# A change to a kernel

A Trainium2 kernel in Tile. Each change is traced through the code before it is run; then its result is given, and at the end why.

## The inputs

From the reference program:

~~~python
kernel_name = 'mk_seq_preln_d1_jaxref_r4_85541d'
_drawn_inputs = setup_inputs
def setup_inputs(seed: int=0):
    np.random.seed(seed)
    _w = jnp.asarray
    def _L0_attn_setup():
        import jax, jax.numpy as jnp
        import numpy as np
        B, T, D, H = (64, 128, 256, 256)
        key = jax.random.key(seed)
        k1, k2, k3 = jax.random.split(key, 3)
        scale = 0.02
        return {'x': jax.random.normal(k1, (B, T, D), dtype=jnp.float32), 'Wi': jax.random.normal(k2, (H, D), dtype=jnp.float32) * scale, 'bi': jnp.zeros((H,), dtype=jnp.float32), 'Wh': jax.random.normal(k3, (H, H), dtype=jnp.float32) * scale, 'bh': jnp.zeros((H,), dtype=jnp.float32)}
    _L0_attn_in = _L0_attn_setup()
    def _L0_ffn_setup():
        import jax, jax.numpy as jnp
        import numpy as np
        B, T, D = (4, 512, 256)
        H, DH, E, SEL = (8, 64, 5, 2)
        def _topk_mask(logits, k):
            _, idx = jax.lax.top_k(logits, k)
            return jnp.sum(jax.nn.one_hot(idx, logits.shape[-1], dtype=logits.dtype), axis=-2)
        key = jax.random.key(seed)
        ks = jax.random.split(key, 7)
        s = 0.02
        x = jax.random.normal(ks[0], (B, T, D), dtype=jnp.float32)
        Wq = jax.random.normal(ks[1], (D, H * DH), dtype=jnp.float32) * s
        Wk = jax.random.normal(ks[2], (D, H * DH), dtype=jnp.float32) * s
        Ws = jax.random.normal(ks[3], (D, H * E), dtype=jnp.float32) * s
        Wd = jax.random.normal(ks[4], (D, H * E), dtype=jnp.float32) * s
        Wv = jax.random.normal(ks[5], (E, D, DH), dtype=jnp.float32) * s
        Wo = jax.random.normal(ks[6], (E, DH, D), dtype=jnp.float32) * s
        return {'x': x, 'Wq': Wq, 'Wk': Wk, 'Ws': Ws, 'Wd': Wd, 'Wv': Wv, 'Wo': Wo}
    _L0_ffn_in = _L0_ffn_setup()
    _d = {'L0_attn_x': _L0_attn_in['x'], 'L0_attn_Wi': _L0_attn_in['Wi'], 'L0_attn_bi': _L0_attn_in['bi'], 'L0_attn_Wh': _L0_attn_in['Wh'], 'L0_attn_bh': _L0_attn_in['bh'], 'L0_ffn_Wq': _L0_ffn_in['Wq'], 'L0_ffn_Wk': _L0_ffn_in['Wk'], 'L0_ffn_Ws': _L0_ffn_in['Ws'], 'L0_ffn_Wd': _L0_ffn_in['Wd'], 'L0_ffn_Wv': _L0_ffn_in['Wv'], 'L0_ffn_Wo': _L0_ffn_in['Wo']}
    _x0 = _d['L0_attn_x']
    _d['L0_attn_x'] = jax.random.normal(jax.random.fold_in(jax.random.key(seed), 1), (2, 2048, 256), dtype=_x0.dtype)
    del _x0
    return _d
def setup_inputs(seed=0):
    import zlib
    import numpy as np
    out = dict(_drawn_inputs(seed))
    spreads = {'L0_attn_bi': (0.0, 0.1), 'L0_attn_bh': (0.0, 0.1)}
    factors = {'L0_ffn_Wq': 8.0,
     'L0_ffn_Wk': 8.0,
     'L0_ffn_Ws': 7.448,
     'L0_ffn_Wd': 5.795,
     'L0_ffn_Wv': 2.752,
     'L0_ffn_Wo': 2.773}
    for name, (base, spread) in spreads.items():
        noise = np.random.default_rng([zlib.crc32(name.encode()), seed]).standard_normal(out[name].shape)
        drawn = base * np.exp(spread * noise) if base else spread * noise
        out[name] = jnp.asarray(drawn.astype(out[name].dtype))
    for name, factor in factors.items():
        out[name] = (out[name] * factor).astype(out[name].dtype)
    return out
~~~

## The kernel

This version passes the check below.

~~~python
from contextlib import ExitStack
import concourse.bass as bass
import concourse.tile as tile
from concourse import mybir
from concourse.masks import make_identity
from concourse._compat import with_exitstack
F32 = mybir.dt.float32
I32 = mybir.dt.int32
AF = mybir.ActivationFunctionType
ALU = mybir.AluOpType
AX = mybir.AxisListType
P = 128
EPS = 1e-5
PSUM = bass.MemoryType.PSUM
@with_exitstack
def rnn_then_switchhead_kernel(
    ctx: ExitStack,
    tc: tile.TileContext,
    x: bass.AP,
    WiT: bass.AP,
    bi: bass.AP,
    WhT: bass.AP,
    bh: bass.AP,
    Wq: bass.AP,
    Wk: bass.AP,
    Ws: bass.AP,
    Wd: bass.AP,
    Wv: bass.AP,
    Wo: bass.AP,
    out: bass.AP,
):
    nc = tc.nc
    B, T, D = x.shape
    E, _, DH = Wv.shape
    H = Wq.shape[1] // DH
    KC = D // P
    NCH = T // P
    NP = H // 2
    QB = 512
    NQ = T // QB
    QS = QB // P
    ED = E * DH
    HE = H * E
    SCALE = float(DH) ** -0.5
    const = ctx.enter_context(tc.tile_pool(name="const", bufs=1))
    keep = ctx.enter_context(tc.tile_pool(name="keep", bufs=1))
    rw = ctx.enter_context(ExitStack())
    rconst = rw.enter_context(tc.tile_pool(name="rconst", bufs=1))
    xt = []
    for c in range(NCH):
        t = rconst.tile([P, B, D], F32, tag=f"x{c}", name=f"x{c}")
        xt.append(t)
    dram = ctx.enter_context(tc.tile_pool(name="dram", bufs=1, space=bass.MemoryType.DRAM))
    x1d = dram.tile([NCH, P, B, D], F32, name="x1d")
    xvd = dram.tile([B, NCH // 4, P, 4, DH, E], F32, name="xvd")
    def load_x(c):
        nc.sync.dma_start(
            out=xt[c], in_=x.rearrange("b (n s) d -> s n b d", s=NCH)[c]
        )
    load_x(0)
    wi = rconst.tile([P, KC, D], F32, name="wi")
    wh = rconst.tile([P, KC, D], F32, name="wh")
    bias = rconst.tile([P, 2, KC], F32, name="bias")
    bsum = rconst.tile([P, KC], F32, name="bsum")
    nc.scalar.dma_start(out=wi, in_=WiT.rearrange("(c p) h -> p c h", p=P))
    nc.scalar.dma_start(out=wh, in_=WhT.rearrange("(c p) h -> p c h", p=P))
    with nc.allow_non_contiguous_dma(reason="two columns of biases"):
        nc.scalar.dma_start(out=bias[:, 0, :], in_=bi.rearrange("(c p) -> p c", p=P))
        nc.scalar.dma_start(out=bias[:, 1, :], in_=bh.rearrange("(c p) -> p c", p=P))
    nc.vector.tensor_tensor(bsum, bias[:, 0, :], bias[:, 1, :], ALU.add)
    ident = const.tile([P, P], F32, name="ident")
    make_identity(nc, ident)
    for c in range(1, NCH):
        load_x(c)
    wsd = const.tile([P, KC, 2 * HE], F32, name="wsd")
    nc.scalar.dma_start(out=wsd[:, :, 0:HE], in_=Ws.rearrange("(c p) g -> p c g", p=P))
    nc.scalar.dma_start(out=wsd[:, :, HE:], in_=Wd.rearrange("(c p) g -> p c g", p=P))
    wq = const.tile([P, KC, H * DH], F32, name="wq")
    wk = const.tile([P, KC, H * DH], F32, name="wk")
    wv = const.tile([P, KC, E, DH], F32, name="wv")
    wo = const.tile([P, (ED + P - 1) // P, D], F32, name="wo")
    nc.sync.dma_start(out=wq, in_=Wq.rearrange("(c p) h -> p c h", p=P))
    nc.sync.dma_start(out=wk, in_=Wk.rearrange("(c p) h -> p c h", p=P))
    for kc in range(KC):
        nc.sync.dma_start(
            out=wv[:, kc], in_=Wv[:, kc * P : (kc + 1) * P, :].rearrange("e p k -> p e k")
        )
    wo_rows = Wo.rearrange("e k d -> (e k) d")
    o_chunks = [(i, min(P, ED - i)) for i in range(0, ED, P)]
    for i, (r0, n) in enumerate(o_chunks):
        nc.sync.dma_start(out=wo[0:n, i, :], in_=wo_rows[r0 : r0 + n, :])
    fold = const.tile([P, DH], F32, name="fold")
    nc.vector.tensor_tensor(fold, ident[:, 0:DH], ident[:, DH:P], ALU.add)
    ones32 = const.tile([P, 32], F32, name="ones32")
    nc.vector.memset(ones32, 1.0)
    lower = const.tile([P, E, E], F32, name="lower")
    nc.vector.memset(lower, 0.0)
    for e in range(1, E):
        nc.vector.memset(lower[:, e, 0:e], 1.0)
    xn2T = keep.tile([P, KC, B, T], F32, name="xn2T")
    gates_all = keep.tile([P, NCH, B, 2 * HE], F32, name="gates_all")
    gates = [gates_all[:, c] for c in range(NCH)]
    def layer_norm(pool, dst, src, nm):
        st = pool.tile([P, B, 6], F32, tag="ln_st", name=f"st{nm}")
        mv = pool.tile([P, B, 2], F32, tag="ln_mv", name=f"mv{nm}")
        for b in range(B):
            nc.vector.bn_stats(st[:, b, :], src[:, b, :])
            nc.vector.bn_aggr(mv[:, b, :], st[:, b, :])
        v = pool.tile([P, B], F32, tag="ln_v", name=f"v{nm}")
        nc.vector.tensor_scalar(v, mv[:, :, 1], EPS, None, ALU.add)
        half = pool.tile([P, B], I32, tag="ln_i", name=f"i{nm}")
        nc.vector.tensor_scalar(half, v.bitcast(I32), 1, None, ALU.logical_shift_right)
        y = pool.tile([P, B], I32, tag="ln_y", name=f"y{nm}")
        nc.vector.tensor_scalar(y, half, -1.0, float(0x5F3759DF), ALU.mult, ALU.add)
        y = y.bitcast(F32)
        for n in range(4):
            a = pool.tile([P, B], F32, tag="ln_a", name=f"a{nm}_{n}")
            nc.vector.scalar_tensor_tensor(a, y, -0.5, y, ALU.mult, ALU.mult)
            h = pool.tile([P, B], F32, tag="ln_h", name=f"h{nm}_{n}")
            nc.vector.tensor_tensor(h, a, v, ALU.mult)
            z = pool.tile([P, B], F32, tag="ln_z", name=f"z{nm}_{n}")
            nc.vector.scalar_tensor_tensor(z, h, 1.5, y, ALU.add, ALU.mult)
            y = z
        for b in range(B):
            nc.vector.tensor_scalar(
                dst[:, b, :],
                src[:, b, :],
                mv[:, b, 0:1],
                y[:, b : b + 1],
                ALU.subtract,
                ALU.mult,
            )
    S = NCH
    NS = P
    rst = rw.enter_context(tc.tile_pool(name="rst", bufs=1))
    xi = rst.tile([P, KC, S, B, NS], F32, name="xi")
    hs = rst.tile([P, KC, S, B, NS], F32, name="hs")
    ends = rst.tile([P, KC, B, NS + 1], F32, name="ends")
    ones = rst.tile([P, 1], F32, name="ones")
    nc.vector.memset(ends, 0.0)
    nc.vector.memset(ones, 1.0)
    with tc.tile_pool(name="prep", bufs=2) as pp, tc.tile_pool(
        name="lna", bufs=3
    ) as lnp, tc.tile_pool(name="ps_xi", bufs=4, space=PSUM) as ps_xi, tc.tile_pool(
        name="ps_t", bufs=2, space=PSUM
    ) as ps_t:
        for c in range(NCH):
            xn = pp.tile([P, B, D], F32, tag="xn", name=f"xn{c}")
            layer_norm(lnp, xn, xt[c], f"a{c}")
            tp = ps_t.tile([P, KC, B, P], F32, tag="tp", name=f"tpa{c}")
            for kc in range(KC):
                for b in range(B):
                    nc.tensor.transpose(
                        tp[:, kc, b, :], xn[:, b, kc * P : (kc + 1) * P], ident
                    )
            xnT = pp.tile([P, KC, B, P], F32, tag="xnT", name=f"xnT{c}")
            nc.vector.tensor_copy(xnT, tp)
            for mc in range(KC):
                px = ps_xi.tile([P, B, P], F32, tag="px", name=f"px{c}_{mc}")
                for kc in range(KC):
                    nc.tensor.matmul(
                        px.rearrange("p b n -> p (b n)"),
                        lhsT=wi[:, kc, mc * P : (mc + 1) * P],
                        rhs=xnT[:, kc].rearrange("p b n -> p (b n)"),
                        start=kc == 0,
                        stop=kc == KC - 1,
                    )
                nc.scalar.activation(
                    xi[:, mc, c], px, AF.Identity, bias=bsum[:, mc : mc + 1]
                )
    TOL = 4 * 2.0**-23
    with tc.tile_pool(name="step", bufs=3) as sp, tc.tile_pool(
        name="ps_h", bufs=1, space=PSUM
    ) as ps_h, tc.tile_pool(name="ps_c", bufs=1, space=PSUM) as ps_c:
        def run(nm, from_zero, keep_states):
            prev = None if from_zero else (lambda kc, b: ends[:, kc, b, 0:NS])
            for s in range(S):
                dst = {}
                if keep_states:
                    h = hs[:, :, s]
                elif s == S - 1:
                    h = ends[:, :, :, 1:]
                else:
                    h = sp.tile([P, KC, B, NS], F32, tag="h", name=f"h{nm}_{s}")
                for b in range(B):
                    if prev is None:
                        for mc in range(KC):
                            nc.scalar.activation(h[:, mc, b, :], xi[:, mc, s, b, :], AF.Tanh)
                        continue
                    ph = [
                        ps_h.tile([P, NS], F32, tag=f"ph{b}_{mc}", name=f"ph{nm}_{s}_{b}_{mc}")
                        for mc in range(KC)
                    ]
                    pre = sp.tile([P, KC, NS], F32, tag=f"pre{b}", name=f"pre{nm}_{s}_{b}")
                    for mc in range(KC):
                        for kc in range(KC):
                            nc.tensor.matmul(
                                ph[mc],
                                lhsT=wh[:, kc, mc * P : (mc + 1) * P],
                                rhs=prev(kc, b),
                                start=kc == 0,
                                stop=kc == KC - 1,
                            )
                        nc.vector.tensor_tensor(
                            pre[:, mc, :], ph[mc], xi[:, mc, s, b, :], ALU.add
                        )
                        nc.scalar.activation(h[:, mc, b, :], pre[:, mc, :], AF.Tanh)
                prev = lambda kc, b, h=h: h[:, kc, b, :]
        run("a", True, False)
        run("b", False, True)
        N = KC * B * NS
        off = sp.tile([P, KC, B, NS], F32, tag="off", bufs=1, name="off")
        nc.vector.tensor_tensor(off, hs[:, :, S - 1], ends[:, :, :, 1:], ALU.subtract)
        good = sp.tile([P, KC, B, NS], F32, tag="good", bufs=1, name="good")
        nc.vector.tensor_scalar(good, off, TOL, None, ALU.is_le)
        nc.vector.scalar_tensor_tensor(good, off, -TOL, good, ALU.is_ge, ALU.mult)
        count = sp.tile([P, 1], F32, tag="count", bufs=1, name="count")
        nc.vector.tensor_reduce(count, good.rearrange("p c b n -> p (c b n)"), AX.X, ALU.add)
        pc = ps_c.tile([1, 1], F32, tag="pc", name="pc")
        nc.tensor.matmul(pc, lhsT=count, rhs=ones, start=True, stop=True)
        again = sp.tile([1, 1], I32, tag="again", bufs=1, name="again")
        nc.vector.tensor_scalar(again, pc, float(P * N) - 0.5, None, ALU.is_lt)
        flag = nc.values_load(again[0:1, 0:1], min_val=0, max_val=1)
        with tc.If(flag > 0):
            with tc.For_i(0, NS - 2, 1):
                nc.vector.tensor_copy(ends[:, :, :, 1:], hs[:, :, S - 1])
                run("c", False, True)
    with tc.tile_pool(name="rnn", bufs=2) as rp, tc.tile_pool(
        name="ln", bufs=3
    ) as lnp, tc.tile_pool(name="ps_tb", bufs=2, space=PSUM) as ps_t, tc.tile_pool(
        name="ps_g", bufs=2, space=PSUM
    ) as ps_g:
        def after(c):
            x1 = xt[c]
            xn = rp.tile([P, B, D], F32, tag="xn2", name=f"xn2_{c}")
            gl = rp.tile([P, B, 2 * HE], F32, tag="gl", name=f"gl{c}")
            def residual():
                tp = ps_t.tile([P, B, KC, P], F32, tag="tp", name=f"tpb{c}")
                for b in range(B):
                    for kc in range(KC):
                        nc.tensor.transpose(
                            tp[:, b, kc, :],
                            hs[:, kc, c, b, :],
                            ident,
                        )
                nc.vector.tensor_tensor(
                    x1, x1, tp.rearrange("p b c d -> p b (c d)"), ALU.add
                )
                nc.sync.dma_start(out=x1d[c], in_=x1)
            def norm():
                layer_norm(lnp, xn, x1, f"b{c}")
            def turn():
                tp = ps_t.tile([P, KC, B, P], F32, tag="tp", name=f"tpc{c}")
                for kc in range(KC):
                    for b in range(B):
                        nc.tensor.transpose(
                            tp[:, kc, b, :], xn[:, b, kc * P : (kc + 1) * P], ident
                        )
                nc.vector.tensor_copy(xn2T[:, :, :, c * P : (c + 1) * P], tp)
            def logits():
                pg = ps_g.tile([P, B, 2 * HE], F32, tag="pg", name=f"pg{c}")
                for b in range(B):
                    for kc in range(KC):
                        nc.tensor.matmul(
                            pg[:, b, :],
                            lhsT=xn2T[:, kc, b, c * P : (c + 1) * P],
                            rhs=wsd[:, kc, :],
                            start=kc == 0,
                            stop=kc == KC - 1,
                        )
                nc.vector.tensor_copy(gl, pg)
            def choose():
                G = B * 2 * H
                g = gl.rearrange("p b (h e) -> p (b h) e", e=E)
                other = g.unsqueeze(2).to_broadcast([P, G, E, E])
                own = g.unsqueeze(3).to_broadcast([P, G, E, E])
                gt = rp.tile([P, G, E, E], F32, tag="gt", bufs=1, name=f"gt{c}")
                eq = rp.tile([P, G, E, E], F32, tag="eq", bufs=1, name=f"eq{c}")
                nc.vector.tensor_tensor(gt, other, own, ALU.is_gt)
                nc.vector.tensor_tensor(eq, other, own, ALU.is_equal)
                eqf = eq.rearrange("p g e f -> p g (e f)")
                nc.vector.tensor_tensor(
                    eqf,
                    eqf,
                    lower.rearrange("p e f -> p (e f)").unsqueeze(1).to_broadcast([P, G, E * E]),
                    ALU.mult,
                )
                nc.vector.tensor_tensor(gt, gt, eq, ALU.add)
                rank = rp.tile([P, G, E], F32, tag="rank", name=f"rank{c}")
                nc.vector.tensor_reduce(rank, gt, AX.X, ALU.add)
                nc.vector.tensor_scalar(
                    gates[c].rearrange("p b (h e) -> p (b h) e", e=E),
                    rank,
                    1.5,
                    None,
                    ALU.is_lt,
                )
                sg = rp.tile([P, B, HE], F32, tag="sg", name=f"sg{c}")
                nc.scalar.activation(sg, gl[:, :, 0:HE], AF.Sigmoid)
                nc.vector.tensor_tensor(
                    gates[c][:, :, 0:HE], gates[c][:, :, 0:HE], sg, ALU.mult
                )
            return [residual, norm, turn, logits, choose]
        for c in range(NCH):
            for f in after(c):
                f()
    rw.close()
    U_T = NCH // 4
    LAG = U_T + 2
    RING = 2 * (LAG + 1) + 2
    big = ctx.enter_context(tc.tile_pool(name="big", bufs=1))
    ap = ctx.enter_context(tc.tile_pool(name="attn", bufs=2))
    ps_s = ctx.enter_context(tc.tile_pool(name="ps_s", bufs=2, space=PSUM))
    ps_o = ctx.enter_context(tc.tile_pool(name="ps_o", bufs=1, space=PSUM))
    ps_m = ctx.enter_context(tc.tile_pool(name="ps_m", bufs=2, space=PSUM))
    def misc(shape, nm):
        return ps_m.tile(shape, F32, tag="m", name=nm)
    heads = [(b, h) for b in range(B) for h in range(H)]
    units = [(i, n) for i in range(len(heads)) for n in range(NQ)]
    NT = len(units) * U_T
    k_of, v_of, q_of, xq_of, y_of = {}, {}, {}, {}, {}
    ring, m_of, mm_of, mx_of, top_of, o_of, den_of = {}, {}, {}, {}, {}, {}, {}
    HC = NCH // 2
    def keys(i, part):
        b, h = heads[i]
        if part == 0:
            k_of[i] = ap.tile([P, HC, P], F32, tag="k", name=f"k{i}")
        pk = misc([P, HC // 2, P], f"pk{i}_{part}")
        c0 = part * HC
        xc = xn2T[:, :, b, :].rearrange("p k (c o n) -> p k c o n", o=2, n=P)
        for kc in range(KC):
            for o in range(2):
                nc.tensor.matmul(
                    pk[o * DH : (o + 1) * DH],
                    lhsT=wk[:, kc, h * DH : (h + 1) * DH],
                    rhs=xc[:, kc, c0 // 2 : (c0 + HC) // 2, o, :],
                    start=kc == 0,
                    stop=kc == KC - 1,
                )
        nc.scalar.copy(k_of[i][:, c0 // 2 : (c0 + HC) // 2, :], pk)
    def queries(i, part):
        b, h = heads[i]
        pq = misc([P, QB], f"pq{i}_{part}")
        for kc in range(KC):
            for o in range(2):
                n = 2 * part + o
                nc.tensor.matmul(
                    pq[o * DH : (o + 1) * DH, :],
                    lhsT=wq[:, kc, h * DH : (h + 1) * DH],
                    rhs=xn2T[:, kc, b, n * QB : (n + 1) * QB],
                    start=kc == 0,
                    stop=kc == KC - 1,
                )
        q = ap.tile([P, QB], F32, tag="q", name=f"q{i}_{part}")
        qs = ap.tile([P, QB], F32, tag="qs", name=f"qs{i}_{part}")
        nc.scalar.mul(q, pq, SCALE)
        nc.sync.dma_start(out=qs[0:DH, :], in_=q[DH:P, :])
        nc.sync.dma_start(out=qs[DH:P, :], in_=q[0:DH, :])
        q_of[i, 2 * part] = (q, qs)
        q_of[i, 2 * part + 1] = (qs, q)
    def experts(b, c):
        if c % 4 == 0:
            xq_of["x", b] = ap.tile([P, 4, DH, E], F32, tag="xw", bufs=1, name=f"xw{b}_{c}")
        pv = misc([P, E, DH], f"pv{b}_{c}")
        for kc in range(KC):
            nc.tensor.matmul(
                pv.rearrange("p e k -> p (e k)"),
                lhsT=xn2T[:, kc, b, c * P : (c + 1) * P],
                rhs=wv[:, kc].rearrange("p e k -> p (e k)"),
                start=kc == 0,
                stop=kc == KC - 1,
            )
        nc.scalar.copy(xq_of["x", b][:, c % 4], pv.rearrange("p e k -> p k e"))
        if c % 4 == 3:
            nc.sync.dma_start(out=xvd[b, c // 4], in_=xq_of["x", b])
    def fetch(i, part):
        xq = ap.tile([P, 4, DH, E], F32, tag="xq", bufs=1, name=f"xq{i}_{part}")
        nc.sync.dma_start(out=xq, in_=xvd[heads[i][0], part])
        xq_of[i, part] = xq
    def mix(i, part):
        b, h = heads[i]
        if part == 0:
            v_of[i] = ap.tile([P, NCH, DH], F32, tag="v", name=f"v{i}")
        w = gates_all[:, 4 * part : 4 * part + 4, b, h * E : (h + 1) * E]
        pr = ap.tile([P, 4, DH, E], F32, tag="pr", bufs=1, name=f"pr{i}_{part}")
        nc.vector.tensor_tensor(
            pr, xq_of.pop((i, part)), w.unsqueeze(2).to_broadcast([P, 4, DH, E]), ALU.mult
        )
        xq_of["p", i, part] = pr
    def mix_sum(i, part):
        pr = xq_of.pop(("p", i, part))
        nc.vector.tensor_reduce(v_of[i][:, 4 * part : 4 * part + 4, :], pr, AX.X, ALU.add)
    def scores(t):
        i, n = units[t // HC]
        c = t % HC
        ss = ps_s.tile([P, 2, QB], F32, tag="s", name=f"s{t}")
        for o in range(2):
            half = slice(o * DH, (o + 1) * DH)
            nc.tensor.matmul(
                ss[:, o, :],
                lhsT=k_of[i][half, c, :],
                rhs=q_of[i, n][o][half, :],
                start=True,
                stop=True,
            )
        return ss
    def stage(t, ss):
        p = ap.tile([P, 2, QB], F32, tag="p", bufs=RING, name=f"p{t}")
        nc.scalar.copy(p, ss)
        ring[t] = p
    def largest(t, ss):
        u, c = t // HC, t % HC
        if c == 0:
            return
        if c == 1:
            m_of[u] = ap.tile([P, 2, QB], F32, tag="mx", bufs=1, name=f"m{u}")
        nc.vector.tensor_tensor(m_of[u], ss, ring[t - 1] if c == 1 else m_of[u], ALU.max)
        if c == HC - 1:
            mm_of[u] = ap.tile([P, QB], F32, tag="mm", bufs=1, name=f"mm{u}")
            m = m_of.pop(u)
            nc.vector.tensor_tensor(mm_of[u], m[:, 0, :], m[:, 1, :], ALU.max)
    def turn_max(u):
        pm = misc([P, QS, P], f"pm{u}")
        mm = mm_of.pop(u)
        for s in range(QS):
            nc.tensor.transpose(pm[:, s, :], mm[:, s * P : (s + 1) * P], ident)
        mx_of[u] = (pm, ap.tile([P, QS], F32, tag="mq", name=f"mq{u}"))
    def reduce_max(u):
        pm, mq = mx_of[u]
        nc.vector.tensor_reduce(mq, pm, AX.X, ALU.max)
    def spread_max(u):
        _, mq = mx_of.pop(u)
        pt = misc([P, QS, P], f"pt{u}")
        for s in range(QS):
            nc.tensor.transpose(pt[:, s, :], mq[:, s : s + 1].to_broadcast([P, P]), ident)
        top_of[u] = ap.tile([P, QB], F32, tag="top", name=f"top{u}")
        nc.scalar.copy(top_of[u], pt.rearrange("p s q -> p (s q)"))
    def subtract(t):
        u, c = t // HC, t % HC
        p = ring[t]
        nc.gpsimd.tensor_tensor(
            p, p, top_of[u].unsqueeze(1).to_broadcast([P, 2, QB]), ALU.subtract
        )
    def exponential(t):
        nc.scalar.activation(ring[t], ring[t], AF.Exp)
    def products(t):
        u, c = t // HC, t % HC
        i, _ = units[u]
        if c == 0:
            o_of[u] = ps_o.tile([P, QB], F32, tag="o", name=f"o{u}")
        for o in range(2):
            nc.tensor.matmul(
                o_of[u][o * DH : (o + 1) * DH, :],
                lhsT=v_of[i][:, 2 * c + o, :],
                rhs=ring[t][:, o, :],
                start=c == 0,
                stop=c == HC - 1,
            )
    def sums(t):
        u, c = t // HC, t % HC
        if c == 0:
            den_of[u] = ps_o.tile([P, QB], F32, tag="d", name=f"d{u}")
        for g in range(4):
            nc.tensor.matmul(
                den_of[u][32 * g : 32 * (g + 1), :],
                lhsT=ones32,
                rhs=ring[t + g // 2][:, g % 2, :],
                start=c == 0,
                stop=c == HC - 2,
                tile_position=(0, 32 * g),
            )
        ring.pop(t)
        ring.pop(t + 1)
    def take(u):
        os = ap.tile([P, QB], F32, tag="os", bufs=1, name=f"os{u}")
        nc.scalar.copy(os, o_of.pop(u))
        o_of["s", u] = os
    def take_sums(u):
        ds = ap.tile([P, QB], F32, tag="ds", bufs=1, name=f"ds{u}")
        nc.scalar.copy(ds, den_of.pop(u))
        den_of["s", u] = ds
    def close(u):
        i, n = units[u]
        b, h = heads[i]
        os, ds = o_of.pop(("s", u)), den_of.pop(("s", u))
        pd = misc([P, QS, P], f"pd{u}")
        for s in range(QS):
            nc.tensor.transpose(pd[:, s, :], ds[:, s * P : (s + 1) * P], ident)
        po = misc([P, QS, DH], f"po{u}")
        for s in range(QS):
            nc.tensor.matmul(
                po[:, s, :], lhsT=os[:, s * P : (s + 1) * P], rhs=fold, start=True, stop=True
            )
        den = ap.tile([P, QS], F32, tag="den", name=f"den{u}")
        nc.vector.tensor_reduce(
            den, pd.rearrange("p s (g r) -> p s g r", r=32)[:, :, :, 0], AX.X, ALU.add
        )
        rec = ap.tile([P, QS], F32, tag="rec", name=f"rec{u}")
        nc.vector.reciprocal(rec, den)
        mask = gates_all[:, n * QS : (n + 1) * QS, b, HE + h * E : HE + (h + 1) * E]
        mr = ap.tile([P, QS, E], F32, tag="mr", name=f"mr{u}")
        nc.vector.tensor_tensor(
            mr, mask, rec.unsqueeze(2).to_broadcast([P, QS, E]), ALU.mult
        )
        if h == 0:
            y_of[b, n] = ap.tile([P, QS, E, DH], F32, tag="y", bufs=NQ, name=f"y{b}_{n}")
        y = y_of[b, n]
        pr = y if h == 0 else ap.tile([P, QS, E, DH], F32, tag="pro", bufs=1, name=f"pro{u}")
        nc.vector.tensor_tensor(
            pr,
            po.unsqueeze(2).to_broadcast([P, QS, E, DH]),
            mr.unsqueeze(3).to_broadcast([P, QS, E, DH]),
            ALU.mult,
        )
        o_of["p", u] = (y, pr)
    def gather(u):
        y, pr = o_of.pop(("p", u))
        if y is not pr:
            nc.vector.tensor_tensor(y, y, pr, ALU.add)
    yT_of = {}
    def turn_out(b, c):
        yf = y_of[b, c // QS][:, c % QS].rearrange("p e k -> p (e k)")
        py = misc([P, len(o_chunks), P], f"py{b}_{c}")
        for k, (r0, m) in enumerate(o_chunks):
            nc.tensor.transpose(py[0:m, k, :], yf[:, r0 : r0 + m], ident)
        yT = ap.tile([P, len(o_chunks), P], F32, tag="yT", bufs=1, name=f"yT{b}_{c}")
        full = sum(m == P for _, m in o_chunks)
        nc.scalar.copy(yT[:, 0:full, :], py[:, 0:full, :])
        for k, (r0, m) in enumerate(o_chunks):
            if m < P:
                nc.scalar.copy(yT[0:m, k, :], py[0:m, k, :])
        z = ap.tile([P, D], F32, tag="z", name=f"z{b}_{c}")
        nc.sync.dma_start(out=z, in_=x1d[c, :, b, :])
        yT_of[b, c] = (yT, z)
    def project_out(b, c):
        yT, z = yT_of.pop((b, c))
        pz = misc([P, D], f"pz{b}_{c}")
        for k, (r0, m) in enumerate(o_chunks):
            nc.tensor.matmul(
                pz,
                lhsT=yT[0:m, k, :],
                rhs=wo[0:m, k, :],
                start=k == 0,
                stop=k == len(o_chunks) - 1,
            )
        nc.vector.tensor_tensor(z, pz, z, ALU.add)
        nc.sync.dma_start(out=out[b].rearrange("(n s) d -> s n d", s=NCH)[c], in_=z)
    before, behind = {}, {}
    def at(table, T, f, *a):
        table.setdefault(T, []).append(lambda: f(*a))
    H_T = NQ * U_T
    for i, (b, h) in enumerate(heads):
        T0 = i * H_T
        if i > 0:
            at(before, T0 - 2 * U_T + 1, keys, i, 0)
            at(before, T0 - 2 * U_T + 3, queries, i, 0)
            at(before, T0 - U_T + 1, keys, i, 1)
        at(before, T0 + 1, queries, i, 1)
        for part in range(4):
            T = T0 + LAG - 4 * U_T + U_T * part if i > 0 else T0 + part + 1
            at(behind, T - 1, fetch, i, part)
            at(before, T, mix, i, part)
            at(before, T + 1 if i > 0 else T, mix_sum, i, part)
        if h == H - 3 and b + 1 < B:
            for c in range(NCH):
                at(behind, T0 + c, experts, b + 1, c)
    for u, (i, n) in enumerate(units):
        b, h = heads[i]
        T1 = (u + 1) * U_T
        at(before, T1, turn_max, u)
        at(before, T1, reduce_max, u)
        at(behind, T1, spread_max, u)
        at(behind, T1 + LAG, close, u)
        at(before, T1 + LAG + 1, gather, u)
        if h == H - 1:
            for s in range(QS):
                at(behind, T1 + LAG + 1 + s, turn_out, b, n * QS + s)
                at(before, T1 + LAG + 2 + s, project_out, b, n * QS + s)
    with tc.manual_schedule():
        keys(0, 0)
        queries(0, 0)
        keys(0, 1)
        for c in range(NCH):
            experts(0, c)
        for T in range(NT + LAG + U_T + 4):
            new = [t for t in (2 * T, 2 * T + 1) if T < NT]
            sub = [t for t in (2 * (T - LAG + 1), 2 * (T - LAG + 1) + 1) if 0 <= t < 2 * NT]
            old = [t for t in (2 * (T - LAG), 2 * (T - LAG) + 1) if 0 <= t < 2 * NT]
            u_old = (T - LAG) // U_T - 1
            done = (T - LAG) % U_T == 0 and 0 <= u_old < len(units)
            if done:
                take(u_old)
            if old:
                exponential(old[1])
            for t in new:
                ss = scores(t)
                stage(t, ss)
                largest(t, ss)
            if done:
                take_sums(u_old)
            for t in sub:
                subtract(t)
            for f in before.pop(T, []):
                f()
            for t in old:
                products(t)
            if old:
                sums(old[0])
            if sub:
                exponential(sub[0])
            for f in behind.pop(T, []):
                f()
        assert not before and not behind
def kernel(
    L0_attn_x,
    L0_attn_Wi,
    L0_attn_bi,
    L0_attn_Wh,
    L0_attn_bh,
    L0_ffn_Wq,
    L0_ffn_Wk,
    L0_ffn_Ws,
    L0_ffn_Wd,
    L0_ffn_Wv,
    L0_ffn_Wo,
):
    import numpy as np
    import concourse.bacc as bacc
    from concourse.bass_utils import run_bass_kernel_spmd
    ins = {
        "x": L0_attn_x,
        "WiT": np.asarray(L0_attn_Wi).T,
        "bi": L0_attn_bi,
        "WhT": np.asarray(L0_attn_Wh).T,
        "bh": L0_attn_bh,
        "Wq": L0_ffn_Wq,
        "Wk": L0_ffn_Wk,
        "Ws": L0_ffn_Ws,
        "Wd": L0_ffn_Wd,
        "Wv": L0_ffn_Wv,
        "Wo": L0_ffn_Wo,
    }
    nc = bacc.Bacc("TRN2", target_bir_lowering=False, num_devices=1)
    arrays, args = {}, []
    for name, a in ins.items():
        a = np.ascontiguousarray(a)
        arrays[f"in_{name}"] = a
        args.append(
            nc.dram_tensor(f"in_{name}", a.shape, mybir.dt.from_np(a.dtype), kind="ExternalInput").ap()
        )
    o = nc.dram_tensor("out_0", tuple(L0_attn_x.shape), F32, kind="ExternalOutput").ap()
    with tile.TileContext(nc) as tc:
        rnn_then_switchhead_kernel(tc, *args, o)
    r = run_bass_kernel_spmd(nc, [arrays], core_ids=[0])
    return r.results[0]["out_0"]
~~~

## The check

Each version is built for the chip and then run in the instruction-level simulator with its race detector on. The run must end, and the outputs must be finite and agree with the reference within bounds. A version can fail by a data race, a semaphore race, a deadlock, NaN or inf, wrong values, a read of memory that it has not written, or a refusal by the build. The simulator fills memory that was never written with NaN and refuses most reads of bytes that still belong to an earlier tile. Tile gives a tile its slot at its first write; tiles of one tag take their slots in the order in which the code first writes them, while other ready work may be reordered; a deadlock over slots is found when the kernel is built.

## Change 1, to the kernel above

~~~diff
--- before.py
+++ after.py
@@ -557,10 +557,10 @@
             at(before, T0 - U_T + 1, keys, i, 1)
         at(before, T0 + 1, queries, i, 1)
         for part in range(4):
-            T = T0 + LAG - 4 * U_T + U_T * part if i > 0 else T0 + part + 1
-            at(behind, T - 1, fetch, i, part)
-            at(before, T, mix, i, part)
-            at(before, T + 1 if i > 0 else T, mix_sum, i, part)
+            T = T0 + U_T * (part - 3) if i > 0 else T0 + part
+            at(behind if i > 0 else before, T - 1 if i > 0 else T, fetch, i, part)
+            at(behind, T, mix, i, part)
+            at(before, T + 1, mix_sum, i, part)
         if h == H - 3 and b + 1 < B:
             for c in range(NCH):
                 at(behind, T0 + c, experts, b + 1, c)
~~~

### Trace

1. The diff, hunk by hunk.
 - `T`: for i > 0 it goes from `T0 + LAG - 4*U_T + U_T*part` to `T0 + U_T*(part-3)`; for i = 0 from `part + 1` to `part`.
 - `fetch` (tag "xq", bufs=1, reads `xvd`): for i = 0 it moves into `before` at T; for i > 0 it stays in `behind` at T-1.
 - `mix` (tag "pr", bufs=1) moves from `before` to `behind` at T.
 - `mix_sum` (first write of tag "v", bufs=2) is always in `before` at T+1.
 - No shape, operand or engine changes.

2. Constants. T = 2048 gives NCH = 16, HC = 8, U_T = 4, LAG = 6, H_T = 16 and NT = 256, so T0 = 16i. Old parts ran at T0-10, -6, -2, +2. New parts run at T0-12, -8, -4, 0, with sums at T0-11, -7, -3, +1. Head 0 has sums at 1, 2, 3, 4.

3. Are values ready for `products`? Head i's first products are at T0+6, where `2 * c + o` covers chunks 0..3. The last sum is at T0+1, or at 4 for head 0. Every part is written before its read, so this closes.

4. Could "xq" be overwritten or missing? Head 0: `fetch(0,p)` is in `before` at p and `mix(0,p)` in `behind` at p. The next fetch is in `before` at p+1, after that mix. At T = 3 `behind` holds `mix(0,3)` and then `fetch(1,0)`, because the loop over i appends head 0 first. Later heads fetch at T-1 and mix at T, four steps apart. The single slot suffices.

5. Could "pr" be held too long? `mix(0,0)` is in `behind` at 0 and its sum in `before` at 1; `mix(0,1)` is in `behind` at 1. At the handover `mix_sum(0,3)` is in `before` at 4 and `mix(1,0)` in `behind` at 4. Each sum precedes the next mix, so this closes.

6. Is `xvd` written before it is fetched? `experts(0, c)` all precede the loop. For b = 1, `experts` runs at head 5, T = 80..95. The first fetch for head 8 is in `behind` at 128-13 = 115. Closed by `nc.sync.dma_start(out=xvd[b, c // 4], ...)` coming earlier.

7. Is a "v" slot free at the first write? The tile is named in `mix` at part 0, but gets its slot at the write in `mix_sum(i,0)`, T = T0-11. With bufs=2, `v_of[i]` takes the slot of `v_of[i-2]`. Head i-2 has t up to 32(i-2)+31, and `old` handles it at T = 16(i-2)+15+6 = T0-11. That is the same T.

8. By hand for i = 2: T0 = 32 and part 0 has T = 20. At T = 21 the code runs `for f in before.pop(T, [])`, hence `mix_sum(2, 0)`, and only afterwards `for t in old: products(t)` with t = 30, 31. Those are unit 3, head 0, c = 6, 7, reading `v_of[0][:, 12..15]`. Live "v" tiles at that moment are `v_of[0]`, with reads still to come, and `v_of[1]`, written at 5, 9, 13, 17. Both slots are taken, and the third tile's first write stands ahead of the last reads of the first.

9. Did the old table have this? The old first sum for i = 2 was at 32-10+1 = 23, two steps after products at 21, so the slot was free in written order. The change moved it two steps earlier and across that line. It recurs for every i from 2 to 15.

10. Could the engines escape it? The reduce is on VectorE and the products are on TensorE. Products 30 and 31 need `exponential(30)` from T = 20 and `exponential(31)` from the start of T = 21, plus ring data already subtracted. Nothing there needs a VectorE instruction later than the reduce. The only `before` entry at 21 is that sum. With order kept only per engine, the wait would resolve at run time. However, these lines stand in `with tc.manual_schedule():`, where code order is the schedule. A release depends on all accessors of `v_of[0]`, and four of those come after the instruction that needs the slot. Placing instructions in written order therefore needs a release that cannot be placed yet. How far the block lets engines run ahead is not in the printed lines.

11. Remaining places: the `assert not before and not behind` holds, since the largest mix_sum T is 241. No SBUF growth occurs. Operands of `mix` and `mix_sum` are unchanged.

12. Weighing: fetch, product and data order all close. The single fault is the "v" slot at T = 21, a first write ahead of the final reads of the tile two heads back. If slots are given in written order under the manual schedule, the build finds a cycle there. The forecast is a slot deadlock at build, with doubt left by the absence of a per-engine cycle.

Verdict before the run: it deadlocks (chance of passing: 27 in 100).

### Result

The version passed the check. It also gave the right result on a Trainium2 chip.

## Why change 1 passed

A near version deadlocked:

~~~text
DeadlockException: Deadlock detected!
Tile xq1_1_3579 (needed by I-3580, InstDMACopy from kernel.py::378) is waiting for a slot of tag 'xq' of pool 'attn' (bufs=1); all of that tag's slots are held by xq1_0_3476.
Tile pr1_0_3501 (needed by I-3502, InstTensorTensor from kernel.py::386) is waiting for a slot of tag 'pr' of pool 'attn' (bufs=1); all of that tag's slots are held by pr0_3_3498.
Tile s12_3528 (needed by I-3529, InstMatmult from kernel.py::399) is waiting for a slot of tag 's' of pool 'ps_s' (bufs=2); all of that tag's slots are held by s10_3510, s11_3516.
If the tiles on a line above must be live at the same time, raise bufs= for their tag or give some of them another tag.
[cut]
~~~

From that version to this one:

~~~diff
--- before.py
+++ after.py
@@ -558,6 +558,6 @@
         at(before, T0 + 1, queries, i, 1)
         for part in range(4):
-            T = T0 + U_T * (part - 3) if i > 0 else T0 + part + 1
-            at(behind, T - 1, fetch, i, part)
+            T = T0 + U_T * (part - 3) if i > 0 else T0 + part
+            at(behind if i > 0 else before, T - 1 if i > 0 else T, fetch, i, part)
             at(behind, T, mix, i, part)
             at(before, T + 1, mix_sum, i, part)
~~~

The place most easily broken is the handover from head 0 to head 1 on tag "pr" (`bufs=1`). The near version used `T = part + 1` for head 0. `mix(0, 3)` and `mix(1, 0)` then both ran in `behind` at 4, with `mix_sum(0, 3)` only in `before` at 5. Mix and sum are both `nc.vector` instructions. The second mix waited for a slot that only a later instruction of its own engine would free. The message says so: pr1_0_3501 waits while pr0_3_3498 holds the slot.

The other lines likely follow from this. xq1_1 waits for xq1_0, which the blocked mix reads. s12 waits for s10 and s11, whose `largest` likely stands behind that mix on VectorE.

With `T0 + part`, `mix(0, 3)` is at 3 and its sum in `before` at 4, ahead of `mix(1, 0)` in `behind` at 4. `fetch` moves into `before` at T so that it still precedes its own mix.

Tag "v" also holds. `mix_sum(2, 0)` at 21 waits for products 30 and 31, written after it, but those are on TensorE. Their inputs come from `subtract` at 20, `exponential` at 20 and 21, and older sums, none behind that wait. The rule, read from code and message together: a slot wait is fatal when its release depends on work behind the waiter, not merely on later-written code.

The trace in hindsight. Step 10 went wrong. It first found that "the wait would resolve at run time", then dropped this for "Placing instructions in written order therefore needs a release that cannot be placed yet". That took `tc.manual_schedule()` to impose one order across all engines, which no printed line states. Step 12 turned the assumption into the forecast while admitting "the absence of a per-engine cycle".

The check was at hand. At T = 21 the releases are TensorE products whose inputs need no VectorE instruction after `mix_sum(2, 0)`, and `scores` and `largest` for that T are written before it. No path leads back to the waiting sum, so there is no cycle.

Step 5 closed the "pr" handover correctly, by the same comparison of sum and next mix that explains the near version's deadlock (there the sum is at 5, here at 4), but did not rank it as the risky place. Step 11 supports the assert with the largest mix_sum T, 241, alone. The latest entry is `project_out` at 267, still inside the loop, which ends at 269.

To carry over. When moved code in a `tc.manual_schedule()` region makes a tile's first write precede the last reads of its slot's old tile, follow those reads' engine and inputs back: it deadlocks if no other slot of the tag can come free and they depend on something behind the waiting write, as when both stand on one engine whose order the region fixes. A release on another engine that needs nothing behind the wait resolved here.
